# A change to a kernel

A Trainium2 kernel in raw Bass. Each change is traced through the code before it is run; then its result is given, and at the end why.

## The inputs

From the reference program:

~~~python
kernel_name = 'mk_gnn_resnorm_d1_gnn_r8_3a8f78'
_drawn_inputs = setup_inputs
def setup_inputs(seed: int=0):
    np.random.seed(seed)
    _w = jnp.asarray
    def _rec_inputs():
        import jax
        import jax.numpy as jnp
        _gk = jax.random.key(seed)
        x = -8.776e-05 + 1 * jax.random.normal(jax.random.fold_in(_gk, 1), (6250, 256), jnp.float32)
        _s = jax.random.randint(jax.random.fold_in(_gk, 2), (100000,), 0, 6250, jnp.int32)
        _d = jax.random.randint(jax.random.fold_in(_gk, 3), (100000,), 0, 6250, jnp.int32)
        _loop = jnp.arange(6250, dtype=jnp.int32)
        src = jnp.concatenate([_s, _d, _loop])
        dst = jnp.concatenate([_d, _s, _loop])
        _o = jnp.argsort(dst, stable=True)
        src = src[_o]
        dst = dst[_o]
        edge_type_16 = jax.random.randint(jax.random.fold_in(_gk, 12), (206250,), 0, 16, jnp.int32)
        edge_weight1 = jax.random.uniform(jax.random.fold_in(_gk, 13), (206250, 1), jnp.float32, 0.0, 0.999998)
        return (x, src, dst, edge_type_16, edge_weight1)
    x, src, dst, edge_type_16, edge_weight1 = _rec_inputs()
    def _L0_gnn_setup():
        import jax, jax.numpy as jnp
        import numpy as np
        N_NODES = 2500
        N_EDGES = 40000
        NUM_RELS = 16
        IN_FEAT = 256
        OUT_FEAT = 256
        key = jax.random.key(seed)
        k_h, k_w, k_n, k_s, k_d, k_r = jax.random.split(key, 6)
        h = jax.random.normal(k_h, (N_NODES, IN_FEAT), dtype=jnp.float32)
        weight = jax.random.normal(k_w, (NUM_RELS, IN_FEAT, OUT_FEAT), dtype=jnp.float32)
        norm = jax.random.uniform(k_n, (N_EDGES, 1), dtype=jnp.float32)
        src = jax.random.randint(k_s, (N_EDGES,), 0, N_NODES, dtype=jnp.int32)
        dst = jax.random.randint(k_d, (N_EDGES,), 0, N_NODES, dtype=jnp.int32)
        rel_type = jax.random.randint(k_r, (N_EDGES,), 0, NUM_RELS, dtype=jnp.int32)
        return {'h': h, 'weight': weight, 'norm': norm, 'src': src, 'dst': dst, 'rel_type': rel_type}
    _L0_gnn_all = _L0_gnn_setup()
    _L0_gnn_in = {k: v for k, v in _L0_gnn_all.items() if k in ('weight',)}
    del _L0_gnn_all
    return {'x': x, 'src': src, 'dst': dst, 'edge_type_16': edge_type_16, 'edge_weight1': edge_weight1, 'L0_gnn_weight': _L0_gnn_in['weight']}
def setup_inputs(seed=0):
    import zlib
    import numpy as np
    out = dict(_drawn_inputs(seed))
    spreads = {}
    factors = {}
    for name, (base, spread) in spreads.items():
        noise = np.random.default_rng([zlib.crc32(name.encode()), seed]).standard_normal(out[name].shape)
        drawn = base * np.exp(spread * noise) if base else spread * noise
        out[name] = jnp.asarray(drawn.astype(out[name].dtype))
    for name, factor in factors.items():
        out[name] = (out[name] * factor).astype(out[name].dtype)
    return out
~~~

## The kernel

This version passes the check below. Parts that the changes do not touch are left out, as marked.

~~~python
from collections import namedtuple
from contextlib import ExitStack
from itertools import count
from math import ceil, sqrt
import concourse.bass as bass
from concourse import mybir
ALU = mybir.AluOpType
ACT = mybir.ActivationFunctionType
AX_X = mybir.AxisListType.X
F32 = mybir.dt.float32
F32R = mybir.dt.float32r
I32 = mybir.dt.int32
P = 128
EPS = 1e-5
SB = 128
UNIT = 1
SPREAD = 3.9
def windows(nodes, edges):
    degree = edges / nodes
    sigma = sqrt(degree)
    tiles = ceil((degree * SB + SPREAD * sigma * sqrt(SB)) / P)
    spans = []
    for b in range(0, SB, UNIT):
        first = degree * b - SPREAD * sigma * sqrt(b)
        last = degree * (b + UNIT) + SPREAD * sigma * sqrt(b + UNIT)
        spans.append((max(0, int(first // P)), min(tiles - 1, int(last // P))))
    found = []
    for t in range(tiles):
        units = [b for b, (first, last) in enumerate(spans) if first <= t <= last]
        found.append((UNIT * units[0], UNIT * (units[-1] + 1)))
    return found
def part_windows(degree, nodes, tiles):
    sigma = sqrt(degree)
    found = []
    for j in range(tiles):
        hit = [b for b in range(nodes)
               if max(0, degree * b - SPREAD * sigma * sqrt(b)) // P <= j
               <= min(tiles - 1, (degree * (b + 1) + SPREAD * sigma * sqrt(b + 1) + P - 1) // P)]
        if hit:
            found.append((hit[0], hit[-1] + 1))
    return found
Step = namedtuple("Step", "row column first end parts")
def build(nc, x, src, dst, rel, norm, weight, out):
    N, F = x.shape
    E = src.shape[0]
    R = weight.shape[0]
    KH = F // P
    NB = ceil(N / SB)
    LAST = N - (NB - 1) * SB
    WIN = windows(N, E)
    CT = len(WIN)
    CE = CT * P
    GN = 512 // R
    GROUPS = SB // GN
    OPEN = 2
    RING = 11
    PARTS = ceil(N / GN)
    PT = 10
    BT = GROUPS * PT
    PART_EDGES = PT * P
    SHARED = 6
    DEGREE = E / N
    WMAX = max(end - first for first, end in WIN) * R
    FIRST_ENDS = (4, 9, 13, 17, 22, 26, 30, 34)
    SROW = 330
    SROWS = E // SROW
    SP = 125
    SC = SROWS // SP
    PACK = 125
    BOUNDS = PARTS - GROUPS
    HALF = BOUNDS // 2
    FIRST_AT, TOTAL_AT = 16, 212
    PAD_DST = 1 << 19
    assert FIRST_ENDS[-1] == CT - 1 <= BT - 1 and GROUPS % OPEN == 0 and PARTS == GROUPS * NB
    assert SROWS * SROW == E and SP * SC == SROWS and 2 * HALF == BOUNDS <= 192 and E % PACK == 0
    plan = [[Step(t, t, first, end, [(g, max(first, g * GN), min(end, (g + 1) * GN)) for g in range(GROUPS)
                                     if first < (g + 1) * GN and end > g * GN])
             for t, (first, end) in enumerate(WIN)]]
    for b in range(1, NB):
        steps = []
        for s in range(GROUPS):
            part, base = GROUPS * b + s, GN * s
            if part > GROUPS:
                steps.append(Step(PT * s, BT + s, base - SHARED, base, [(part - 1, base - SHARED, base)]))
            for j, (first, end) in enumerate(part_windows(DEGREE, min(GN, N - GN * part), PT)):
                steps.append(Step(PT * s + j, PT * s + j, base + first, base + end,
                                  [(part, base + first, base + end)]))
        plan.append(steps)
    LAST_TILES = len([1 for step in plan[NB - 1] if step.row >= BT - PT and step.column < BT])
    length = [len(steps) for steps in plan] + [BT, BT]
    start_of = [sum(length[:b]) for b in range(NB + 3)]
    flat = [(b, step) for b in range(NB) for step in plan[b]]
    opens, closes, row_done = {}, {}, {}
    for n, (b, step) in enumerate(flat):
        row_done[b, step.row] = n
        for part, _, _ in step.parts:
            opens.setdefault(part, n)
            closes[part] = n
    ends = [n for n, (b, step) in enumerate(flat)
            if (step.row in FIRST_ENDS if b == 0 else step.column >= BT or step.row % PT == 4) or n == len(flat) - 1]
    ends_before = [sum(1 for end in ends if end < n) for n in range(len(flat))]
    EVAC_LAG = 4
    HELPED = [b for b in range(4, NB - 1) if b % 3 == 1]
    HELPED_ROW = BT - PT + 6
    AT_ONCE = 8
    FETCH = (16, 32, 24, 32, 24)
    EASED = [b for b in range(6, NB - 1) if b % 4 == 2]
    EASED_ROW = BT - 2 * PT + 6
    EASE = (12,) * 6 + (8,) * 7
    SLOTS = 3
    CONVERT, TURN, COPY, KEYS = range(4)
    FIRST_PREPARE = (14, 15, 16, 17)
    SECOND_PREPARE = (1, 2, 4, 6)
    PREPARE = (18, 21, 26, 31)
    AHEAD = 2
    SEEK_ROW, SEEK_GATHER, SEEK_EDGE, SEEK_TURN, SEEK_TABLE, SEEK_COUNTS, SEEK_COPY = 2, 8, 10, 9, 11, 12, 13
    WEIGHTS_AT = {12 + n * 23 // R: n for n in range(R)}
    WEIGHTS_BEFORE = 2
    SURE = 8
    CONFIRM = 3
    PRODUCT_FROM = 6
    NORM_AT = 10
    ENDED_AT, TOTAL_STEP, FLAG_AT = 12, 14, 18
    def products_at(b, t):
        if b == NB - 1:
            return 2 if PRODUCT_FROM <= t < PRODUCT_FROM + KH * R // 2 else 0
        def upto(t):
            return 0 if t < PRODUCT_FROM else ceil(KH * R * (t - PRODUCT_FROM + 1) / (length[b] - PRODUCT_FROM))
        return upto(t) - upto(t - 1)
    DIRECT = 4
    ET = 125
    NT = E // ET
    NR = 125
    NN = N // NR
    assert NT * ET == E and NN * NR == N and KH * P == F and ET <= P
    acc = nc.dram_tensor("acc", [N, F], F32, kind="Internal").ap()
    packed = nc.dram_tensor("packed", [4, E + PART_EDGES], I32, kind="Internal").ap()
    norm_i = norm.rearrange("e a -> (e a)").bitcast(I32)
    with ExitStack() as ctx:
        def sb(name, shape, dt=F32):
            return ctx.enter_context(nc.sbuf_tensor(name, shape, dt))
        fast = ExitStack()
        def sbf(name, shape, dt=F32):
            return fast.enter_context(nc.sbuf_tensor(name, shape, dt))
        def sem(name):
            return ctx.enter_context(nc.semaphore(name))
# ... lines 147 to 151 left out
        bound_col = sb("bound_col", [P, 2])
        sample_i = sb("sample_i", [P, SC], I32)
        sample = sb("sample", [P, SC])
        below = sb("below", [P, SC, BOUNDS])
        hit_row = sb("hit_row", [P, 2])
        hit_row_i = sb("hit_row_i", [P, 2], I32)
        hit_cnt = sb("hit_cnt", [P, 2])
        first_edge = sb("first_edge", [P, 2])
        first_i = sb("first_i", [1, BOUNDS], I32)
        tiles_row = sb("tiles_row", [1, BOUNDS])
        tiles_i = sb("tiles_i", [1, BOUNDS], I32)
        tiles_of = sb("tiles_of", [P, BOUNDS])
        ones_row = sb("ones_row", [1, P])
        pad_i = sb("pad_i", [64, 2, PART_EDGES // 64], I32)
        raw = sb("raw", [BT, 4, P], I32)
        raw_f = sb("raw_f", [BT, 3, P])
        meta = sb("meta", [P, SLOTS, 4, BT])
        idx = sb("idx", [P, SLOTS, BT], I32)
        key_a = sb("key_a", [P, BT])
        key_all = sb("key_all", [P, BT])
        key = sb("key", [P, SLOTS, BT + GROUPS])
        key_in = sb("key_in", [P, BT + GROUPS])
        key_hit = sb("key_hit", [P, BT + GROUPS])
        tile_no = sb("tile_no", [P, PT])
        hits = sb("hits", [P, 1])
        total = sb("total", [P, 1])
        first_base = sb("first_base", [P, CT])
        first_width = sb("first_width", [P, CT])
        win_base = sb("win_base", [P, BT + GROUPS])
        win_width = sb("win_width", [P, BT + GROUPS])
        block_base = sb("block_base", [P, NB + 1])
        col_iota = sb("col_iota", [P, WMAX])
        rows = sb("rows", [P, BT, F])
        spread = sb("spread", [P, RING, WMAX])
        xr = sb("xr", [P, F])
        direct_idx = sb("direct_idx", [P, DIRECT], I32)
# ... lines 188 to 194 left out
        flag_i = sb("flag_i", [1, 1], I32)
        w_raw = sb("w_raw", [P, 2, KH, F])
        w_parts = sbf("w_parts", [P, R, KH, 2, F], F32R)
        a_hi = sbf("a_hi", [P, 2, KH, R, SB], F32R)
# ... lines 199 to 211 left out
        g_msgT = sb("g_msgT", [P, KH, P])
        g_mask = sb("g_mask", [P, R])
        g_y = sb("g_y", [P, F])
        g_eq = sb("g_eq", [P, P])
        g_dup = sb("g_dup", [P, P])
        g_ndup = sb("g_ndup", [P, 1])
        g_to = sb("g_to", [P, 1])
        g_toi = sb("g_toi", [P, 1], I32)
        n_stat = sb("n_stat", [P, 6])
        n_mv = sb("n_mv", [P, 2])
        n_std = sb("n_std", [P, 1])
        n_rstd = sb("n_rstd", [P, 1])
        n_out = sb("n_out", [P, F])
        ps_a = ctx.enter_context(nc.psum_tensor("ps_a", [P, OPEN, KH, GN * R], F32))
        ps_m = ctx.enter_context(nc.psum_tensor("ps_m", [P, 512], F32))
        ps_i = ctx.enter_context(nc.psum_tensor("ps_i", [P, 512], F32))
        ps_z = ctx.enter_context(nc.psum_tensor("ps_z", [P, 2, 512], F32))
        spare = rows[:, CT:BT, :].rearrange("p t f -> p (t f)")
        hit_dst = spare[:, 0:2 * SROW].bitcast(I32).rearrange("p (q e) -> p q e", q=2)
        bound_row, first_tile, first_near = (spare[:, n:n + BOUNDS]
                                             for n in range(2 * SROW, 2 * SROW + 3 * BOUNDS, BOUNDS))
        unused = below[:, :, :].rearrange("p c b -> p (c b)")
        near_rows, near_src = unused[:, 0:F], unused[0:1, 2 * F:2 * F + P].bitcast(I32)
        NODE = "an edge's source is a node's number, as the row gathers take it too"
        ease_rows, ease_src = unused[:, F:2 * F], unused[0:1, 2 * F + P:2 * F + 2 * P].bitcast(I32)
        hit_cmp = z_rows.rearrange("p n f -> p (n f)")[:, 0:2 * SROW].rearrange("p (q e) -> p q e", q=2)
        ps_f = ps_m[:, 256:512]
        iota = ps_i[:, 0:WMAX]
        ps_t = ps_m[:, 0:KH * P].rearrange("p (k e) -> p k e", k=KH)
        ps_d = ps_z[:, 1, 0:P]
        ps_r = ps_a[:, :, 0, :]
        ps_s = ps_z[:, 0, 0:F]
        general_weights_in = sem("general_weights_in")
        constants_made = sem("constants_made")
        acc_filled = sem("acc_filled")
        general_started = sem("general_started")
        tile_edges_in = sem("tile_edges_in")
        src_rows_in = sem("src_rows_in")
        dst_rows_in = sem("dst_rows_in")
        messages_turned = sem("messages_turned")
        messages_copied = sem("messages_copied")
        relation_multiplied = sem("relation_multiplied")
        relation_added = sem("relation_added")
# ... lines 255 to 285 left out
        spreads_made = sem("spreads_made")
        tiles_summed = sem("tiles_summed")
        a_upper_made = sem("a_upper_made")
        products_made = sem("products_made")
# ... lines 290 to 317 left out
        G = slice(0, ET)
        def wait(eng, s, b, per, more):
            if b * per + more > 0:
                eng.wait_ge(s, b * per + more)
        def blocks(eng, one):
            for k in range(NB + 2):
                one(k, k < NB, 1 <= k <= NB, 2 <= k)
        def signals(n):
            return ends_before[n] + 1 if n >= 0 else 0
        def prepared(b, t, step):
            if b == 0:
                return [1] if t == FIRST_PREPARE[step] else []
            found = [2] if b == 1 and t == SECOND_PREPARE[step] else []
            if t == PREPARE[step] and 3 <= b + AHEAD < NB:
                found.append(b + AHEAD)
            return found
        evacuated_at = {}
        for part, n in closes.items():
            evacuated_at.setdefault(n, []).append(part)
        def columns(b):
            return CT if b == 0 else BT
        def own_tiles(b):
            return [step.row for step in plan[b] if step.column < BT and not helped(b, step.row) and not eased(b, step.row)]
        def helped(b, row):
            return b in HELPED and row == HELPED_ROW
        def eased(b, row):
            return b in EASED and row == EASED_ROW
        def pair(row):
            return row // PT * (SURE // 2) + row % PT // 2
        def is_late(b, row):
            return row % PT >= SURE or (b == 0 and row == CT - 1)
# ... lines 349 to 355 left out
        def arrives(b, row):
            return late_in[row // PT] if is_late(b, row) else rows_in[pair(row)]
        def arrival(b, row):
            if is_late(b, row):
                return late_in[row // PT], 16 if row == CT - 1 else 32
            return rows_in[pair(row)], upto[b, row]
        def fast_sync(sp):
            def load_edges(b):
                for s in range(GROUPS):
                    n = GROUPS * (b - 1) + s
                    first = sp.value_load(first_i[0:1, n:n + 1], min_val=0, max_val=E)
                    sp.dma_start(raw[PT * s:PT * s + PT, :, :],
                                 packed[:, bass.ds(first, PART_EDGES)].rearrange("a (j p) -> j a p", p=P)).then_inc(
                                     edges_in, 16)
            def open_tile(b):
                if b > HELPED[0]:
                    sp.wait_ge(tiles_summed, signals(row_done[b - 3, HELPED_ROW]))
                n = GROUPS * b - 1
                first = sp.value_load(first_i[0:1, n:n + 1], min_val=0, max_val=E)
                sp.dma_start(near_src[:, :], packed[0:1, bass.ds(first + HELPED_ROW % PT * P, P)]).then_inc(
                    near_src_in, 16)
                sp.wait_ge(near_src_in, 16 * (HELPED.index(b) + 1))
# ... lines 378 to 391 left out
            def raw_left(b):
                sp.wait_ge(edges_converted, b)
                sp.wait_ge(edges_turned, b)
            def load_weights(n):
                if n >= 2:
                    sp.wait_ge(w_lower_made, n - 1)
                sp.dma_start(w_raw[:, n % 2, :, :], weight[n, :, :].rearrange("(k p) n -> p k n", p=P)).then_inc(
                    weights_in[n % 2], 16)
            sp.dma_start(direct_idx[:, :], src[0:DIRECT * P].rearrange("(j p) -> p j", p=P),
                         allow_slow_non_contiguous=True).then_inc(direct_idx_in, 16)
            for a, v in enumerate((src, dst, rel, norm_i)):
                sp.dma_start(raw[0:CT, a, :], v[0:CE].rearrange("(j p) -> j p", p=P)).then_inc(edges_in, 16)
            sp.dma_start(sample_i[0:SP, :], dst.rearrange("(p c e) -> p c e", c=SC, e=SROW)[:, :, 0],
                         allow_slow_non_contiguous=True).then_inc(samples_in, 16)
# ... lines 406 to 417 left out
            load_edges(3)
            for b in range(1, NB):
                if b + 3 < NB:
                    raw_left(b + 3)
                    load_edges(b + 3)
# ... lines 423 to 427 left out
                fetch_rows(b, 1)
            sp.wait_ge(rows_normalised, NB)
            EVEN = LAST // 16 * 16
            sp.dma_start(out[(NB - 1) * SB:N - LAST + EVEN, :], z_out[0:EVEN, :]).then_inc(rows_out, 16)
            sp.dma_start(out[N - LAST + EVEN:N, :], z_out[EVEN:LAST, :]).then_inc(rows_out, 16)
            flag = uncounted(sp)
            sp.wait_ge(rows_out, (NB + 1) * 16)
            return flag
        def fast_pool(pool):
            pool.memset(ident[:, :], 0.0).then_inc(constants_made, 1)
            pool.iota(bound_row[:, :], [[GN, BOUNDS]], base=SB, channel_multiplier=0,
                      allow_small_or_imprecise_dtypes=True).then_inc(constants_made, 1)
            pool.iota(bound_col[:, :], [[GN * HALF, 2]], base=SB, channel_multiplier=GN,
                      allow_small_or_imprecise_dtypes=True).then_inc(constants_made, 1)
            pool.wait_ge(constants_made, 3)
            pool.affine_select(out=ident[:, :], in_=ident[:, :], compare_op=ALU.not_equal, fill=1.0,
                               base=0, pattern=[[-1, P]], channel_multiplier=1).then_inc(constants_made, 1)
            pool.iota(tile_no[:, :], [[1, PT]], base=0, channel_multiplier=0,
                      allow_small_or_imprecise_dtypes=True).then_inc(constants_made, 1)
            pool.memset(pad_i[:, 0, :], 0).then_inc(padding_made, 1)
            pool.memset(pad_i[:, 1, :], PAD_DST).then_inc(padding_made, 1)
            pool.iota(block_base[:, :], [[SB * R, NB + 1]], base=0, channel_multiplier=0,
                      allow_small_or_imprecise_dtypes=True).then_inc(constants_made, 1)
            pool.iota(col_iota[:, :], [[1, WMAX]], base=1, channel_multiplier=0,
                      allow_small_or_imprecise_dtypes=True).then_inc(constants_made, 1)
            for width, t0, t1 in runs([(step.end - step.first) * R for step in plan[0]]):
                pool.memset(first_width[:, t0:t1], float(width)).then_inc(window_widths_made, 1)
            gathered = [pool.alloc_register(f"gathered{s}") for s in range(GROUPS)]
            def gather(b, row, arrived):
                index = direct_idx[:, row:row + 1] if b == 0 and row < DIRECT else idx[:, b % SLOTS, row:row + 1]
                pool.indirect_dma_start(rows[:, row, :], None, x,
                                        bass.IndirectOffsetOnAxis(ap=index, axis=0)).then_inc(arrived, 16)
            def confirm(s):
                pool.wait_ge(late_in[s], gathered[s])
                pool.sem_inc(optional_rows_in, 1)
            def buffers_left(b, row):
                used = [row_done[b - 1, r] for r in range(row, row + 5) if (b - 1, r) in row_done]
                if used:
                    pool.wait_ge(tiles_summed, signals(max(used)))
            def gather_first():
                pool.wait_ge(direct_idx_in, 16)
                for t in range(CT):
                    if t == DIRECT:
                        pool.wait_ge(keys_made, 1)
                    if t == SEEK_GATHER:
                        pool.wait_ge(hit_row_made, 1)
                        for q in range(2):
                            pool.indirect_dma_start(hit_dst[0:HALF, q, :], None, dst.rearrange("(r e) -> r e", e=SROW),
                                                    bass.IndirectOffsetOnAxis(ap=hit_row_i[0:HALF, q:q + 1], axis=0),
                                                    bounds_check=SROWS - 1, oob_is_err=False).then_inc(hit_row_in, 16)
                    gather(0, t, arrives(0, t))
                for s in range(GROUPS):
                    pool.reg_mov(gathered[s], 32 if PT * s + PT <= CT else 16)
            def gather_block(b):
                pool.wait_ge(keys_made, b + 1)
                for row in own_tiles(b):
                    s, j = row // PT, row % PT
                    n = GROUPS * (b - 1) + s
                    if row % 5 == 0:
                        buffers_left(b, row)
                    if j == CONFIRM and n > 0:
                        confirm((s - 1) % GROUPS)
                    if j < SURE:
                        gather(b, row, arrives(b, row))
                    elif j == SURE:
                        tiles = pool.value_load(tiles_i[0:1, n:n + 1], min_val=-BOUNDS * P, max_val=BOUNDS * P)
                        with pool.If(tiles > SURE):
                            gather(b, row, late_in[s])
                            pool.reg_add(gathered[s], gathered[s], 16)
                            with pool.If(tiles > SURE + 1):
                                gather(b, row + 1, late_in[s])
                                pool.reg_add(gathered[s], gathered[s], 16)
            gather_first()
            pool.wait_ge(tile_counts_ready, 1)
            for b in range(1, NB):
                gather_block(b)
        def fast_vector(dve):
            seek_step = count(1)
            key_step = count(1)
            def done(ins):
                ins.then_inc(seek_steps, 1)
                dve.wait_ge(seek_steps, next(seek_step))
            def seek_samples():
                dve.wait_ge(samples_in, 16)
                done(dve.tensor_copy(sample[0:SP, :], sample_i[0:SP, :]))
                for c in range(SC):
                    dve.tensor_scalar(below[0:SP, c, :], bound_row[0:SP, :], sample[0:SP, c:c + 1], None,
                                      ALU.is_gt).then_inc(samples_compared, 1)
            B = slice(0, HALF)
            def seek_row():
                dve.wait_ge(samples_counted, 1)
                done(dve.tensor_scalar(hit_row[B, :], ps_f[B, 0:2], -1.0, 0.0, ALU.add, ALU.max))
                dve.tensor_copy(hit_row_i[B, :], hit_row[B, :]).then_inc(hit_row_made, 1)
            def seek_edge():
                dve.wait_ge(hit_row_in, 32)
                for q in range(2):
                    done(dve.tensor_scalar(hit_cmp[B, q, :], hit_dst[B, q, :], bound_col[B, q:q + 1], None, ALU.is_lt))
                    done(dve.reduce_sum(hit_cnt[B, q:q + 1], hit_cmp[B, q, :], axis=AX_X))
                dve.scalar_tensor_tensor(out=first_edge[B, :], in0=hit_row[B, :], scalar=float(SROW),
                                         in1=hit_cnt[B, :], op0=ALU.mult, op1=ALU.add).then_inc(first_edge_made, 1)
            def seek_table():
                dve.wait_ge(first_edge_turned, 2)
                done(dve.tensor_scalar(first_near[0:1, :], ps_f[0:1, FIRST_AT:FIRST_AT + BOUNDS], 1.0 / P,
                                       (1.0 - P) / (2 * P), ALU.mult, ALU.add))
                done(dve.tensor_scalar(first_tile[0:1, :], first_near[0:1, :], float(1 << 23), None, ALU.add))
                done(dve.tensor_scalar(first_near[0:1, :], first_tile[0:1, :], float(-(1 << 23)), None, ALU.add))
                dve.tensor_scalar(first_i[0:1, :], first_near[0:1, :], float(P), None, ALU.mult).then_inc(
                    first_edges_ready, 1)
                done(dve.tensor_tensor(tiles_row[0:1, 0:BOUNDS - 1], first_near[0:1, 1:BOUNDS],
                                       first_near[0:1, 0:BOUNDS - 1], ALU.subtract))
                done(dve.memset(tiles_row[0:1, BOUNDS - 1:BOUNDS], float(LAST_TILES)))
                dve.sem_inc(tile_counts_made, 1)
                dve.tensor_copy(tiles_i[0:1, :], tiles_row[0:1, :]).then_inc(tile_counts_ready, 1)
            def seek_copy():
                later = sorted({step.column: step for step in plan[2]}.items())
                for column, step in later:
                    dve.memset(win_base[:, column:column + 1], float(step.first * R - 1)).then_inc(window_bases_made, 1)
                    dve.memset(win_width[:, column:column + 1], float((step.end - step.first) * R)).then_inc(
                        window_bases_made, 1)
                dve.wait_ge(window_bases_made, len(first_runs) + 3 + 2 * len(later))
                dve.wait_ge(tile_counts_spread, 1)
                dve.tensor_copy(tiles_of[:, :], ps_f[:, FIRST_AT:FIRST_AT + BOUNDS]).then_inc(tile_counts_copied, 1)
            def key_done(ins):
                ins.then_inc(key_steps, 1)
                dve.wait_ge(key_steps, next(key_step))
            def count_keys(upto, width, k):
                key_done(dve.tensor_tensor(key_in[:, 0:upto], key[:, k, 0:upto], width[:, :], ALU.is_le))
                key_done(dve.scalar_tensor_tensor(out=key_hit[:, 0:upto], in0=key[:, k, 0:upto], scalar=1.0,
                                                  in1=key_in[:, 0:upto], op0=ALU.is_ge, op1=ALU.mult))
                key_done(dve.reduce_sum(hits[:, :], key_hit[:, 0:upto], axis=AX_X))
                dve.tensor_tensor(total[:, :], total[:, :], hits[:, :], ALU.add).then_inc(blocks_counted, 1)
            def first_keys():
                dve.wait_ge(edges_copied, 1)
                m = meta[:, 0, :, 0:CT]
                dve.tensor_copy(idx[:, 0, 0:CT], m[:, 0, :]).then_inc(keys_made, 1)
                key_done(dve.scalar_tensor_tensor(out=key_a[:, 0:CT], in0=m[:, 1, :], scalar=float(R), in1=m[:, 2, :],
                                                  op0=ALU.mult, op1=ALU.add))
                key_done(dve.scalar_tensor_tensor(out=key[:, 0, 0:CT], in0=key_a[:, 0:CT], scalar=block_base[:, 0:1],
                                                  in1=first_base[:, :], op0=ALU.subtract, op1=ALU.subtract))
                count_keys(CT, first_width, 0)
            def keys(b):
# ... lines 569 to 584 left out
                for s in range(GROUPS):
                    n = GROUPS * (b - 1) + s
                    key_done(dve.scalar_tensor_tensor(out=key[:, k, PT * s:PT * s + PT], in0=tile_no[:, :],
                                                      scalar=tiles_of[:, n:n + 1], in1=key_all[:, PT * s:PT * s + PT],
                                                      op0=ALU.is_lt, op1=ALU.mult))
                count_keys(BT + GROUPS, win_width, k)
            def normalise(b):
                wait(dve, products_made, b, 1, -1)
                wait(dve, own_rows_in, b, 16, -16)
                dve.tensor_tensor(z_own[:, :], xr[:, :], ps_z[:, b % 2, 0:F], ALU.add).then_inc(upper_added, 1)
                wait(dve, upper_added, b, 1, -1)
                dve.tensor_tensor(z[:, :], z_own[:, :], ps_z[:, b % 2, F:2 * F], ALU.add).then_inc(residual_added, 1)
                wait(dve, residual_added, b, 1, -1)
                dve.bn_stats(z_stat[:, :], z[:, :]).then_inc(variance_steps, 1)
                wait(dve, variance_steps, b, 2, -3)
                dve.bn_aggr(z_mv[:, :], z_stat[:, :]).then_inc(variance_steps, 1)
                wait(dve, deviation_made, b, 1, -1)
                dve.reciprocal(z_rstd[:, :], z_std[:, :]).then_inc(rstd_made, 1)
                wait(dve, rstd_made, b, 1, -1)
                wait(dve, rows_out, b, 16, -32)
                dve.tensor_scalar(z_out[:, :], z[:, :], z_mv[:, 0:1], z_rstd[:, :],
                                  ALU.subtract, ALU.mult).then_inc(rows_normalised, 1)
            def lower_part(part):
                b, g = part // GROUPS, part % GROUPS
                for h in range(KH):
                    dve.wait_ge(a_upper_made, KH * part + h + 1)
                    nodes = min(GN, N - GN * part)
                    at_g = slice(g * GN, g * GN + nodes)
                    dve.tensor_tensor(a_lo[:, b % 2, h, :, at_g],
                                      ps_a[:, g % OPEN, h, 0:nodes * R].rearrange("p (n r) -> p r n", r=R),
                                      a_hi[:, b % 2, h, :, at_g].bitcast(F32), ALU.subtract).then_inc(
                                          a_lower_made, 1)
            def tile_block(b, sums, products, rows_):
                for t in range(length[b]):
                    n = start_of[b] + t
                    if b == NB - 2 and t == ENDED_AT:
                        dve.wait_ge(blocks_counted, NB)
                        dve.sem_inc(count_ended, 1)
                    if b == NB - 2 and t == FLAG_AT:
                        dve.wait_ge(flag_steps, 1)
                        dve.tensor_scalar(flag_f[:, :], ps_f[0:1, TOTAL_AT:TOTAL_AT + 1], float(E), None,
                                          ALU.not_equal).then_inc(flag_steps, 1)
                        dve.wait_ge(flag_steps, 2)
                        dve.tensor_copy(flag_i[:, :], flag_f[:, :]).then_inc(flag_steps, 1)
                    if sums:
                        if b == 0 and t in WEIGHTS_AT:
                            w = WEIGHTS_AT[t]
                            dve.wait_ge(w_upper_made, w + 1)
                            dve.tensor_tensor(w_parts[:, w, :, 1, :], w_raw[:, w % 2, :, :],
                                              w_parts[:, w, :, 0, :].bitcast(F32), ALU.subtract).then_inc(w_lower_made, 1)
                        for ahead in prepared(b, t, KEYS):
                            keys(ahead)
                        if b == 0 and t in seek:
                            seek[t]()
                        step = plan[b][t]
                        width = (step.end - step.first) * R
                        if n >= RING:
                            dve.wait_ge(tiles_summed, signals(n - RING))
                        dve.tensor_scalar(spread[:, n % RING, 0:width], iota[:, 0:width],
                                          key[:, b % SLOTS, step.column:step.column + 1],
                                          meta[:, b % SLOTS, 3, step.row:step.row + 1],
                                          ALU.is_equal, ALU.mult).then_inc(spreads_made, 1)
                    for part in evacuated_at.get(n - EVAC_LAG - 1, ()):
                        lower_part(part)
                    if rows_ and t == NORM_AT:
                        normalise(b)
            first_runs = runs([step.first * R for step in plan[0]])
            for base, t0, t1 in first_runs:
                dve.memset(first_base[:, t0:t1], float(base - 1)).then_inc(window_bases_made, 1)
            dve.memset(spare[:, 2 * SROW + BOUNDS:], 0.0).then_inc(window_bases_made, 1)
            dve.memset(total[:, :], 0.0).then_inc(window_bases_made, 1)
            dve.memset(ones_row[:, :], 1.0).then_inc(window_bases_made, 1)
            dve.memset(ones[:, :], 1.0).then_inc(columns_made, 1)
            dve.memset(eps_col[:, :], EPS).then_inc(columns_made, 1)
            dve.wait_ge(window_bases_made, len(first_runs) + 3)
            dve.wait_ge(window_widths_made, len(runs([step.end - step.first for step in plan[0]])))
            dve.wait_ge(constants_made, 6)
            dve.tensor_copy(iota, col_iota[:, :]).then_inc(columns_made, 1)
            first_keys()
            dve.wait_ge(columns_made, 3)
            seek_samples()
            seek = {SEEK_ROW: seek_row, SEEK_EDGE: seek_edge, SEEK_TABLE: seek_table, SEEK_COPY: seek_copy}
            blocks(dve, tile_block)
        def runs(values):
            starts = [n for n, v in enumerate(values) if n == 0 or v != values[n - 1]]
            return [(values[n], n, m) for n, m in zip(starts, starts[1:] + [len(values)])]
        def fast_scalar(act):
            def convert_edges(b):
                wait(act, edges_in, b, 64, 64)
                wait(act, edges_turned, b, 1, 0)
                C = columns(b)
                act.activation(raw_f[0:C, :, :], raw[0:C, 0:3, :], ACT.Copy).then_inc(edges_converted, 1)
            def copy_edges(b):
                k, C = b % SLOTS, columns(b)
                wait(act, edges_turned, b, 1, 1)
                if b >= SLOTS:
                    act.wait_ge(spreads_made, start_of[b - SLOTS + 1])
                act.activation(meta[:, k, :, 0:C], ps_m[:, 0:4 * C].rearrange("p (a t) -> p a t", a=4),
                               ACT.Copy).then_inc(edges_copied, 1)
            def pack_edges():
                for a, v in enumerate((src, dst, rel, norm_i)):
                    act.dma_start(packed[a, 0:E].rearrange("(p e) -> p e", p=PACK),
                                  v.rearrange("(p e) -> p e", p=PACK)).then_inc(edges_packed, 16)
                act.wait_ge(padding_made, 2)
                for a in range(4):
                    act.dma_start(packed[a, E:E + PART_EDGES].rearrange("(p e) -> p e", p=64),
                                  pad_i[:, int(a == 1), :]).then_inc(edges_packed, 16)
            def evacuate(part):
                b, g = part // GROUPS, part % GROUPS
                act.wait_ge(tiles_summed, signals(closes[part]))
                if g == 0:
                    wait(act, products_made, b, 1, -1)
                nodes = min(GN, N - GN * part)
                for h in range(KH):
                    act.activation(a_hi[:, b % 2, h, :, g * GN:g * GN + nodes],
                                   ps_a[:, g % OPEN, h, 0:nodes * R].rearrange("p (n r) -> p r n", r=R),
                                   ACT.Copy).then_inc(a_upper_made, 1)
            def open_tile(b):
                if b > EASED[0]:
                    act.wait_ge(tiles_summed, signals(row_done[b - 4, EASED_ROW]))
                n = GROUPS * b - 2
                first = act.value_load(first_i[0:1, n:n + 1], min_val=0, max_val=E)
                act.dma_start(ease_src[:, :], packed[0:1, bass.ds(first + EASED_ROW % PT * P, P)]).then_inc(
                    ease_src_in, 16)
            def fetch_rows(part):
# ... lines 710 to 726 left out
            def tile_block(b, sums, products, rows_):
                for t in range(length[b]):
                    if sums:
                        if b == 0 and t in WEIGHTS_AT:
                            n = WEIGHTS_AT[t]
                            act.wait_ge(weights_in[n % 2], 16 * (n // 2 + 1))
                            act.activation(w_parts[:, n, :, 0, :], w_raw[:, n % 2, :, :], ACT.Copy).then_inc(
                                w_upper_made, 1)
                        for ahead in prepared(b, t, CONVERT):
# ... lines 736 to 751 left out
        def fast_tensor(pe):
            def seek_count():
                pe.wait_ge(columns_made, 2)
                pe.wait_ge(edges_copied, 1)
                pe.wait_ge(samples_compared, SC)
                for q in range(2):
                    for c in range(SC):
                        ins = pe.matmul(ps_f[0:HALF, q:q + 1], below[0:SP, c, q * HALF:(q + 1) * HALF],
                                        ones[0:SP, :], start=c == 0, stop=c == SC - 1)
                ins.then_inc(samples_counted, 1)
            def seek_turn():
                pe.wait_ge(first_edge_made, 1)
                for q in range(2):
                    at_q = FIRST_AT + q * HALF
                    pe.transpose(ps_f[0:1, at_q:at_q + HALF], first_edge[0:HALF, q:q + 1],
                                 ident[0:HALF, 0:HALF]).then_inc(first_edge_turned, 1)
            def seek_counts():
                pe.wait_ge(tile_counts_made, 1)
                pe.matmul(ps_f[:, FIRST_AT:FIRST_AT + BOUNDS], ones_row[0:1, :], tiles_row[0:1, :],
                          start=True, stop=True).then_inc(tile_counts_spread, 1)
            def turn_edges(b):
                wait(pe, edges_converted, b, 1, 1)
                wait(pe, edges_copied, b, 1, 0)
                if b == 1:
                    pe.wait_ge(tile_counts_copied, 1)
                C = columns(b)
                for a in range(4):
                    v = raw_f[0:C, a, :] if a < 3 else raw[0:C, a, :].bitcast(F32)
                    ins = pe.transpose(ps_m[:, a * C:(a + 1) * C], v, ident[0:C, 0:C])
                ins.then_inc(edges_turned, 1)
# ... lines 782 to 795 left out
            def tile_block(b, sums, products, rows_):
                done, arrived = 0, set()
                for t in range(length[b]):
                    if sums:
                        n, step = start_of[b] + t, plan[b][t]
                        if b == NB - 2 and t == TOTAL_STEP:
                            pe.wait_ge(count_ended, 1)
                            pe.matmul(ps_f[0:1, TOTAL_AT:TOTAL_AT + 1], total[:, :], ones[:, :], start=True,
                                      stop=True).then_inc(flag_steps, 1)
                        for ahead in prepared(b, t, TURN):
                            turn_edges(ahead)
                        if b == 0 and t == SEEK_TURN:
                            seek_turn()
                        if b == 0 and t == SEEK_COUNTS:
                            seek_counts()
                        pe.wait_ge(spreads_made, n + 1)
                        if step.row not in arrived:
                            arrived.add(step.row)
                            if helped(b, step.row):
                                h = HELPED.index(b)
                                pe.wait_ge(near_rows_in[h % 2], 16 * P * (h // 2 + 1))
                            elif eased(b, step.row):
                                h = EASED.index(b)
                                pe.wait_ge(ease_rows_in[h % 2], 16 * P * (h // 2 + 1))
                            elif b == 0 or step.row % PT < SURE:
                                if arrival(b, step.row) not in arrived:
                                    arrived.add(arrival(b, step.row))
                                    pe.wait_ge(*arrival(b, step.row))
                            elif step.row % PT == SURE:
                                pe.wait_ge(optional_rows_in, GROUPS * (b - 1) + step.row // PT + 1)
                        gathered = rows[:, step.row, :]
                        if helped(b, step.row):
                            gathered = near_rows
                        elif eased(b, step.row):
                            gathered = ease_rows
                        for h in range(KH):
                            for part, begin, stop in step.parts:
                                if opens[part] == n and part >= OPEN:
                                    pe.wait_ge(a_lower_made, KH * (part - OPEN) + h + 1)
                            for part, begin, stop in step.parts:
                                g, zero = part % GROUPS, (part % GROUPS) * GN
                                if begin < 0:
                                    zero -= SB
                                ins = pe.matmul(
                                    ps_a[:, g % OPEN, h, (begin - zero) * R:(stop - zero) * R],
                                    gathered[:, h * P:(h + 1) * P],
                                    spread[:, n % RING, (begin - step.first) * R:(stop - step.first) * R],
                                    start=opens[part] == n, stop=False, skip_group_check=True)
                        if n in ends:
                            ins.then_inc(tiles_summed, 1)
                    if products:
                        for _ in range(products_at(b, t)):
                            product(b, done)
                            done += 1
            pe.wait_ge(constants_made, 4)
            turn_edges(0)
            seek_count()
            blocks(pe, tile_block)
        def uncounted(eng):
            eng.wait_ge(flag_steps, 3)
            return eng.value_load(flag_i[0:1, 0:1], min_val=0, max_val=1)
        def general_sync(sp):
            sp.dma_start(acc, x).then_inc(acc_filled, 16)
            sp.dma_start(w_sb[:, :, :, :], weight.rearrange("r (k p) n -> p r k n", p=P)).then_inc(
                general_weights_in, 16)
            sp.wait_ge(general_started, 1)
            sp.wait_ge(acc_filled, 16)
            with sp.Fori(0, NT) as i:
# ... lines 864 to 878 left out
        def general_pool(pool):
            pool.memset(earlier[:, :], 1.0).then_inc(constants_made, 1)
            pool.iota(rel_iota[:, :], [[1, R]], base=0, channel_multiplier=0,
                      allow_small_or_imprecise_dtypes=True).then_inc(constants_made, 1)
            pool.wait_ge(constants_made, 8)
# ... lines 884 to 902 left out
        def general_vector(dve):
# ... lines 904 to 906 left out
                def done(ins):
                    ins.then_inc(general_steps, 1)
# ... lines 909 to 941 left out
            L = slice(0, NR)
# ... lines 943 to 958 left out
        def general_scalar(act):
            with act.Fori(0, NT) as i:
                act.wait_ge(messages_turned, i * 3 + 2)
                act.activation(g_msgT[:, :, 0:ET], ps_t[:, :, 0:ET], ACT.Copy).then_inc(messages_copied, 1)
            with act.Fori(0, NN) as t:
                act.wait_ge(norm_variance_made, t + 1)
                act.activation(n_std[0:NR, :], n_mv[0:NR, 1:2], ACT.Sqrt, bias=eps_col[0:NR, :]).then_inc(
                    norm_deviation_made, 1)
# ... lines 967 to 985 left out
        def _(sp):
            flag = fast_sync(sp)
            with sp.If(flag == 1):
                general_sync(sp)
        @block.gpsimd
        def _(pool):
            fast_pool(pool)
            with pool.If(uncounted(pool) == 1):
                general_pool(pool)
        @block.vector
        def _(dve):
            fast_vector(dve)
            with dve.If(uncounted(dve) == 1):
                general_vector(dve)
        @block.scalar
        def _(act):
            fast_scalar(act)
            with act.If(uncounted(act) == 1):
                general_scalar(act)
        @block.tensor
        def _(pe):
            fast_tensor(pe)
            with pe.If(uncounted(pe) == 1):
                general_tensor(pe)
_INS = ["x", "src", "dst", "edge_type_16", "edge_weight1", "L0_gnn_weight"]
def kernel(**inputs):
# ... lines 1012 to 1016 left out
    for name in _INS:
        a = np.ascontiguousarray(inputs[name])
        arrays[f"in_{name}"] = a
        args.append(nc.dram_tensor(f"in_{name}", a.shape, mybir.dt.from_np(a.dtype), kind="ExternalInput").ap())
    out = nc.dram_tensor("out", inputs["x"].shape, F32, kind="ExternalOutput").ap()
# ... lines 1022 to 1024 left out
~~~

## The check

Each version is built for the chip and then run in the instruction-level simulator with its race detector on. The run must end, and the outputs must be finite and agree with the reference within bounds. A version can fail by a data race, a semaphore race, a deadlock, NaN or inf, wrong values, a read of memory that it has not written, or a refusal by the build. The simulator fills memory that was never written with NaN and refuses most reads of bytes that still belong to an earlier tile.

## Change 1, to the kernel above

~~~diff
--- before.py
+++ after.py
@@ -54,6 +54,7 @@
     GROUPS = SB // GN
     OPEN = 2
     RING = 11
+    WIDE_FROM, WIDE = 2, 14
     PARTS = ceil(N / GN)
     PT = 10
     BT = GROUPS * PT
@@ -61,7 +62,6 @@
     SHARED = 6
     DEGREE = E / N
     WMAX = max(end - first for first, end in WIN) * R
-    FIRST_ENDS = (4, 9, 13, 17, 22, 26, 30, 34)
     SROW = 330
     SROWS = E // SROW
     SP = 125
@@ -71,7 +71,7 @@
     HALF = BOUNDS // 2
     FIRST_AT, TOTAL_AT = 16, 212
     PAD_DST = 1 << 19
-    assert FIRST_ENDS[-1] == CT - 1 <= BT - 1 and GROUPS % OPEN == 0 and PARTS == GROUPS * NB
+    assert CT <= BT and GROUPS % OPEN == 0 and PARTS == GROUPS * NB
     assert SROWS * SROW == E and SP * SC == SROWS and 2 * HALF == BOUNDS <= 192 and E % PACK == 0
     plan = [[Step(t, t, first, end, [(g, max(first, g * GN), min(end, (g + 1) * GN)) for g in range(GROUPS)
                                      if first < (g + 1) * GN and end > g * GN])
@@ -96,9 +96,15 @@
         for part, _, _ in step.parts:
             opens.setdefault(part, n)
             closes[part] = n
-    ends = [n for n, (b, step) in enumerate(flat)
-            if (step.row in FIRST_ENDS if b == 0 else step.column >= BT or step.row % PT == 4) or n == len(flat) - 1]
+    ends = list(range(len(flat)))
     ends_before = [sum(1 for end in ends if end < n) for n in range(len(flat))]
+    slot_of, last_user, user = [], [], {}
+    for n in range(len(flat)):
+        later = n - start_of[WIDE_FROM]
+        slot_of.append(n % RING if later < 0 else
+                       (start_of[WIDE_FROM] + later % WIDE) % RING if later % WIDE < RING else later % WIDE)
+        last_user.append(user.get(slot_of[n], -1))
+        user[slot_of[n]] = n
     EVAC_LAG = 4
     HELPED = [b for b in range(4, NB - 1) if b % 3 == 1]
     HELPED_ROW = BT - PT + 6
@@ -107,6 +113,7 @@
     EASED = [b for b in range(6, NB - 1) if b % 4 == 2]
     EASED_ROW = BT - 2 * PT + 6
     EASE = (12,) * 6 + (8,) * 7
+    LOWER_LAG = 9
     SLOTS = 3
     CONVERT, TURN, COPY, KEYS = range(4)
     FIRST_PREPARE = (14, 15, 16, 17)
@@ -118,7 +125,7 @@
     WEIGHTS_BEFORE = 2
     SURE = 8
     CONFIRM = 3
-    PRODUCT_FROM = 6
+    PRODUCT_FROM = 8
     NORM_AT = 10
     ENDED_AT, TOTAL_STEP, FLAG_AT = 12, 14, 18
     def products_at(b, t):
@@ -230,7 +237,15 @@
         hit_dst = spare[:, 0:2 * SROW].bitcast(I32).rearrange("p (q e) -> p q e", q=2)
         bound_row, first_tile, first_near = (spare[:, n:n + BOUNDS]
                                              for n in range(2 * SROW, 2 * SROW + 3 * BOUNDS, BOUNDS))
-        unused = below[:, :, :].rearrange("p c b -> p (c b)")
+        over_below = below.rearrange("p c b -> p (c b)")
+        fit = SC * BOUNDS // WMAX
+        assert WIDE - RING <= fit
+        def spread_at(n):
+            later = slot_of[n] - RING
+            if later < 0:
+                return spread[:, slot_of[n], :]
+            return over_below[:, later * WMAX:later * WMAX + WMAX]
+        unused = w_raw.rearrange("p a k n -> p (a k n)")
         near_rows, near_src = unused[:, 0:F], unused[0:1, 2 * F:2 * F + P].bitcast(I32)
         NODE = "an edge's source is a node's number, as the row gathers take it too"
         ease_rows, ease_src = unused[:, F:2 * F], unused[0:1, 2 * F + P:2 * F + 2 * P].bitcast(I32)
@@ -460,8 +475,8 @@
             def confirm(s):
                 pool.wait_ge(late_in[s], gathered[s])
                 pool.sem_inc(optional_rows_in, 1)
-            def buffers_left(b, row):
-                used = [row_done[b - 1, r] for r in range(row, row + 5) if (b - 1, r) in row_done]
+            def buffer_left(b, row):
+                used = [row_done[b - 1, r] for r in ([row, row + 1] if row % PT == SURE else [row]) if (b - 1, r) in row_done]
                 if used:
                     pool.wait_ge(tiles_summed, signals(max(used)))
             def gather_first():
@@ -483,8 +498,8 @@
                 for row in own_tiles(b):
                     s, j = row // PT, row % PT
                     n = GROUPS * (b - 1) + s
-                    if row % 5 == 0:
-                        buffers_left(b, row)
+                    if j <= SURE:
+                        buffer_left(b, row)
                     if j == CONFIRM and n > 0:
                         confirm((s - 1) % GROUPS)
                     if j < SURE:
@@ -638,13 +653,13 @@
                             seek[t]()
                         step = plan[b][t]
                         width = (step.end - step.first) * R
-                        if n >= RING:
-                            dve.wait_ge(tiles_summed, signals(n - RING))
-                        dve.tensor_scalar(spread[:, n % RING, 0:width], iota[:, 0:width],
+                        if last_user[n] >= 0:
+                            dve.wait_ge(tiles_summed, signals(last_user[n]))
+                        dve.tensor_scalar(spread_at(n)[:, 0:width], iota[:, 0:width],
                                           key[:, b % SLOTS, step.column:step.column + 1],
                                           meta[:, b % SLOTS, 3, step.row:step.row + 1],
                                           ALU.is_equal, ALU.mult).then_inc(spreads_made, 1)
-                    for part in evacuated_at.get(n - EVAC_LAG - 1, ()):
+                    for part in evacuated_at.get(n - LOWER_LAG, ()):
                         lower_part(part)
                     if rows_ and t == NORM_AT:
                         normalise(b)
@@ -839,7 +854,7 @@
                                 ins = pe.matmul(
                                     ps_a[:, g % OPEN, h, (begin - zero) * R:(stop - zero) * R],
                                     gathered[:, h * P:(h + 1) * P],
-                                    spread[:, n % RING, (begin - step.first) * R:(stop - step.first) * R],
+                                    spread_at(n)[:, (begin - step.first) * R:(stop - step.first) * R],
                                     start=opens[part] == n, stop=False, skip_group_check=True)
                         if n in ends:
                             ins.then_inc(tiles_summed, 1)
~~~

### Trace

1. The hunks, in order.
   - `WIDE_FROM, WIDE = 2, 14` is added and `FIRST_ENDS` removed; the assert becomes `CT <= BT`.
   - `ends` becomes every step, so `signals(n)` is n+1 on `tiles_summed`. `slot_of` and `last_user` are new tables.
   - `LOWER_LAG = 9` replaces 5 for `lower_part`; `PRODUCT_FROM` goes from 6 to 8.
   - `spread_at` puts slots 11 to 13 in `below`; `unused` (near and ease rows and indices) moves to `w_raw`.
   - `buffers_left`, one wait per five rows, becomes `buffer_left` per row.
   - DVE waits on `last_user[n]`; DVE writes and PE reads through `spread_at(n)`.

2. Shapes. N=6250, E=206250, R=16, DEGREE=33, NB=49, GN=32, GROUPS=4, BT=40, SC=5, BOUNDS=192. CT = ceil((4224+253.5)/128) = 35, so `CT <= BT` holds.

3. Does `assert WIDE - RING <= fit` hold? `fit` is 960 // WMAX, so WMAX must be at most 320, or 20 nodes. With margin 22.404·sqrt(b):
   - Tile 30 starts at node 109 (3630+235.0 = 3865 reaches 3840, while 3830.9 does not) and ends at 128: 19 nodes.
   - Tile 29 runs 105..124: 19. Tile 28 runs 101..120: 19.
   - Tile 27 runs 98..116: 18. Tiles 26 and 25 give 18. Tile 31 is clipped at 128 and narrower.
   
   WMAX is 304, fit is 3, and 3·304 = 912 floats fit in 960. Later windows are about 13 nodes, or 208 columns, and fit too.

4. Slots. Below `start_of[2]` the slot is n % 11. From there later%14 in 0..10 continues the ring from `start_of[2] % 11`, and 11..13 are the extra slots. The first 11 steps inherit the step 11 back; the extras have no user at first (-1, no wait); at later=14 the slot is that of later=0, 14 back. `last_user` is read before `user` is updated, so the wait is on the true previous reader. The PE increment hangs on the last matmul of the step, and the Trainium skill's TensorE page says matmuls complete in program order, so n+1 covers both halves.

5. Is `below` free at block 2? Its writers are DVE's `seek_samples`, its readers PE's `seek_count`, and `seek_row` has `dve.wait_ge(samples_counted, 1)` in block 0. The near and ease rows no longer live there. DVE writes columns 0:width before PE reads a subrange under `spreads_made`. The extra slots are safe.

6. Is `w_raw` free when the near and ease DMAs land? It holds 2·2·256 = 1024 floats; the views use 768. The last reads are for weight 15 at t = 12+345//16 = 33 of block 0 on ACT and DVE. Sync's loop at b=1 runs `raw_left(4)`: `edges_converted >= 4` and `edges_turned >= 4`. The turn for block 3 is PE block 1, t=21, after `pe.wait_ge(spreads_made, n + 1)` for block 1 steps, which DVE issues after the weight subtractions on its FIFO queue. The conversion is likewise after ACT's weight copies, and each copy waited for its weight DMA. The calls to `open_tile` sit in unprinted lines; the first helped block is 4 and the first eased is 6. On ACT, any call beyond its block 1 has passed the wait for the same turned edges. The printed `raw_left(4)` closes the sync side if the call is in that loop.

7. Do reuses of those rows remain ordered? `open_tile` waits for `row_done[b-3, HELPED_ROW]` or `row_done[b-4, EASED_ROW]`, now exactly n+1, which follows the last reading matmul. `fetch_rows` is left out, so its own waits cannot be checked.

8. `buffer_left`. Row 0 waits on `row_done[b-1, 0]`, which is the later of the shared step and the j=0 step. At j=8 both rows 8 and 9 are covered, which matches the nested gather of row+1. Row 9 itself does nothing. Helped row 36 and eased row 26 are not gathered by pool.

9. Block 1, rows 35 to 39, overlay `spare`, and `row_done[0, 35..39]` does not exist. Is something racing with `hit_dst` or `first_near`? Pool has waited `keys_made >= 2`, set by DVE at t=17, after `seek_table` (11) and `seek_copy` (13); row 34 was waited on too. No race there.

10. Semaphore races on `rows_in[pair]`: PE waits for the pair's full count at its first row. Pool's next gather on that semaphore comes after `row_done` of the same row, past PE's wait. `late_in` is drained by `confirm` at j=3 of the next part before the next block's optional gathers. For block 0, PE's wait on rows 8 and 9 precedes their `tiles_summed`, and row 34's precedes pool's row 34 wait.

11. Could the pool deadlock? PE at row 38 of block b-1 needs `confirm(3)`, made by pool at row 3 of block b, behind waits on rows 0 to 3 of block b-1. PE passed those long before.

12. `LOWER_LAG` in block 0. Part 0 closes at t=9 and part 2 opens at t=15; DVE lowers part 0 at iteration 18. PE stalls at 15, but `turn_edges(1)` comes before that wait in the same iteration. ACT evacuates part 0 at 13 and copies at 16, so DVE's `keys(1)` at 17 can finish; spread 18 needs only tiles_summed 8. Weight 4 at t=17 depends on DVE's weight 2 at t=14. Part 1 closes at 17, part 3 opens at 23, lowering at 26: spread 26 needs 16. Part 2 closes at 26 and is lowered at 35, where part 4 opens: spread 35 needs 25. There is no cycle.

13. A middle block has 44 steps. Part 4b-1 closes at t=0 and is lowered at t=9; part 4b+1 opens at 12. The next closes at 11, 22 and 33 are lowered at 20, 31 and 42, against openings at 23, 34 and the next block's t=1. PE's first product at t=8 may wait for the lowering at DVE t=9. Does DVE wait for anything past PE t=8 by then? Its spread at 9 waits 14 back, and of PE's work `normalise` at 10 waits only for the previous block's products. `keys` at 31 needs the turn at 21. The body of `product` is left out.

14. The last blocks. `products_at(NB-1)` yields 2 for t=8..23, 32 in all, inside roughly 38 steps. For NB, the final close is `start_of[NB]-1`, lowered at t=8; `upto` reaches 32 at t=39. All parts are still lowered, since n runs on through `start_of`.

15. `idx` slot reuse: `keys(b+2)` at t=31 overwrites block b-1's indices. DVE has by then waited 14 steps back, to t=17 of block b, so those gathers were consumed. PSUM banks of `ps_a` stay guarded by `a_upper_made` and `a_lower_made` per half.

16. No fault is found. The riskiest access is the near and ease DMA into `w_raw`, closed by `sp.wait_ge(edges_turned, b)` as far as printed lines show; next is the later `lower_part`, where every wait traced resolves. The forecast is that the version should pass, with remaining doubt in the unprinted `product`, `fetch_rows` and `open_tile` call sites.

Verdict before the run: it passes the check (chance of passing: 84 in 100).

### Result

The version failed with a semaphore race.

~~~text
SemaphoreRace: Pool (I-17933) increments semaphore 181:rows_in15 from 112 to 128 and is not ordered after PE (I-48124)'s wait for it >= 112, which can be met by Pool (I-17696) (incremented it to 112) and also by this update: on hardware the wait may pass after either.
~~~

## Trying a fix

PE's wait for rows_in15 >= 112 can also be met by Pool's increment to 128, which is not ordered after it. `pair` gives 15 to rows 36 and 37. Blocks 1 to 3 add 32 each, making 96; in helped block 4 Pool gathers only row 37, making 112. PE takes row 36 from `near_rows`, so its pair wait first comes at row 37. Block 5's gather of row 36 waits only for `row_done[4, 36]`, one step too early. The new `buffer_left` set this off: `buffers_left` covered rows 35 to 39. A repair must order that gather after row 37's step. Eased row 26 with row 27, on rows_in11, has the same slip. Waiting in `buffer_left` keeps the other waits per row.

~~~diff
--- before.py
+++ after.py
@@ -477,5 +477,6 @@
                 pool.sem_inc(optional_rows_in, 1)
             def buffer_left(b, row):
-                used = [row_done[b - 1, r] for r in ([row, row + 1] if row % PT == SURE else [row]) if (b - 1, r) in row_done]
+                both = row % PT == SURE or helped(b - 1, row) or eased(b - 1, row)
+                used = [row_done[b - 1, r] for r in ([row, row + 1] if both else [row]) if (b - 1, r) in row_done]
                 if used:
                     pool.wait_ge(tiles_summed, signals(max(used)))
~~~

After a helped or eased block, the gather of row 36 or 26 now waits for the next row's step, whose matmuls follow PE's pair wait. The wait is no later than the old five-row one and concerns the previous block, so no new deadlock is expected. No count or space changes. The remaining risk is a second fault behind this one, most likely in the near and ease fetches into `w_raw`, most of whose call sites are not printed. Chance of passing: 86 in 100.

The patched version passed the check.

The pass confirms that ordering the gather after row 37's step removes the reported race in the simulator; the patched version was not run on a chip. No run isolates the eased branch. The patch cures the fault. Its cost is that after a helped block the gather of row 36, and after an eased block that of row 26, waits one row longer. The try's sentence that a repair must order that gather after row 37's step is too strict: PE's `helped` and `eased` branches could instead have waited for the pair's count as well, which puts that wait ahead of the end of row 36's or row 26's step (not run).

## Why change 1 failed

A wait like this one, for a count of equal DMA increments, is safe from a further such increment only if that increment is ordered after the wait or after the increments it counts. The Trainium skill's DMA page gives the ground: DMAs in flight on one semaphore can fill each other's count. Before the change, `buffers_left` at rows 35 and 25 supplied that order for the whole five-row group. A chip could multiply a stale `rows[:, 37, :]` (not run).

The trace in hindsight. Step 10 went wrong: "PE waits for the pair's full count at its first row." That was assumed for every block, but `if helped(b, step.row):` and the `eased` branch wait on other semaphores, so there the pair's wait moves to row 37 or 27. The step's next claim, that `row_done` of the same row lies past PE's wait, is false there for the same reason. Step 8 had noted that Pool skips rows 36 and 26, but never asked which PE wait their `row_done` still covers.

Step 15 is off by one, without effect here: at t=31 `keys` runs before that step's spread wait, so DVE's spread waits then reach only as far as t=16 (t=19 in block 1, whose spreads still use the ring of 11).

Running block 4 into block 5 with the pair's counts would have shown the missing edge. Step 1 listed the narrowing from five rows to one, and no step asked what the removed wait for row 37's step, ahead of row 36's gather, had protected. Step 16 consequently ranked the `w_raw` access as riskiest and missed the shared semaphore; the patched version passed with that access unchanged.

To carry over. When a coarse wait is narrowed and several transfers share an arrival semaphore, check in every kind of block, including those where one of the rows comes by another path, that the next increment is still ordered after the consumer's wait on that semaphore or after the increments which that wait counts.
